# Four-layer graph network with softmax, gated and relational edge aggregation

A Trainium2 kernel in raw Bass, and a series of changes to it. Each change is traced through the code, then its result is given.

The kernel runs four message-passing layers over 3125 nodes held as 25 blocks of 128 rows, on a `rows` path with 64 edge slots per node or on a `general` path that walks the edges in tiles. In each of the first three passes of `rows` the Vector engine makes one-hot tiles chunk by chunk. The Tensor engine turns them into strips kept in `STR` and multiplies each strip by `TB`, and the Scalar engine copies each product from `bank[4 + par]` into `AGG`. The semaphores `hot_full`, `chunk_saved`, `spmm_done` and `agg_saved` order those steps. Between passes the Vector engine does the row arithmetic: `link` makes the engine wait on `dve_step` for each step passed to it, and `col_ready` with `col_done` frames a column that another engine works on.

## The inputs

The reference program's inputs, by name, type and shape:

~~~text
x: float32 [3125, 128]
src: int32 [103125]
dst: int32 [103125]
edge_type_200: int32 [103125]
edge_weight: float32 [103125]
L0_gnn_W_self: float32 [128, 128]
L0_gnn_b_self: float32 [128]
L0_gnn_W_nb: float32 [128, 128]
L0_gnn_b_nb: float32 [128]
L0_gnn_gamma: float32 [128]
L0_gnn_beta: float32 [128]
L1_gnn_mlp_w1: float32 [256, 64]
L1_gnn_mlp_b1: float32 [64]
L1_gnn_mlp_w2: float32 [64, 1]
L1_gnn_mlp_b2: float32 [1]
L1_gnn_conv_w: float32 [128, 128]
L1_gnn_conv_b: float32 [128]
L2_gnn_rel_emb: float32 [200, 128]
L2_gnn_W_lin: float32 [128, 128]
L2_gnn_W_attn: float32 [1, 128]
~~~

## The kernel

This version passes the check below. Parts that the changes do not touch are left out, as marked.

~~~python
from contextlib import ExitStack
import concourse.bass as bass
from concourse import mybir
F32 = mybir.dt.float32
BF16 = mybir.dt.bfloat16
I32 = mybir.dt.int32
ALU = mybir.AluOpType
ACT = mybir.ActivationFunctionType
AX = mybir.AxisListType
P = 128
N = 3125
F = 128
HID = 64
NREL = 200
E = 103125
B = (N + P - 1) // P
SLOT = 64
NG = -(-B // 4)
PB = (B + 1) // 2
BE = 2 * PB
CW = 16
CPB = P // CW
NCH = PB * CPB
HP, HT = 125, 825
HTP = 832
GT = 16
GC = -(-(E + SLOT) // (P * GT))
EP = GC * P * GT
ST = EP // P
AW = F + 4
AR = B * P + P
B2 = 2 * B
LN_EPS = 1e-5
EPS = 1e-9
BIG = 1e30
def build(nc, x, src, dst, etype, eweight, w_self, b_self, w_nb, b_nb, gamma, beta,
          w1, b1, w2, b2, conv_w, conv_b, rel, w_lin_t, w_attn, out):
    ctx = ExitStack()
    with ctx:
        def sb(name, shape, dt=F32):
            return ctx.enter_context(nc.sbuf_tensor(name, shape, dt))
        def sem(name):
            return ctx.enter_context(nc.semaphore(name))
        X = sb("X", [P, B, F])
        Hn = sb("Hn", [P, B, F])
        TB = sb("TB", [P, B, F])
        AGG = sb("AGG", [P, BE, F])
        STR = sb("STR", [P, 2, 2, B, P])
# ... lines 49 to 51 left out
        STC = stream[:, 0:B2 * P].bitcast(BF16).rearrange("p (a x d) -> p a x d", a=2, x=B2)
        TB3 = stream[:, B2 * P:B2 * P + 3 * B * F // 2].bitcast(BF16).rearrange("p (b w f) -> p b w f", w=3, f=F)
        inT = stream[:, 2 * B * F:2 * B * F + 4 * 4 * P].rearrange("p (a n) -> p a n", a=4)
        GB = [stream[:, i * SLOT * HID:(i + 1) * SLOT * HID] for i in range(2)]
        SB = [t.bitcast(BF16).rearrange("p (x d) -> p x d", d=P) for t in
              (stream[:, 2 * SLOT * HID:2 * SLOT * HID + B2 * P // 2], TB[:].rearrange("p b f -> p (b f)"))]
        aggf = AGG[:].rearrange("p b f -> p (b f)")
        QB = aggf[:, 0:B * HID].rearrange("p (b f) -> p b f", f=HID)
        BC = [stream[:, i * 1024:(i + 1) * 1024].bitcast(BF16) for i in range(4)]
# ... lines 61 to 65 left out
        RV = ewE[:].rearrange("p b s -> p (b s)")
        loT = sb("loT", [P, PB * P], BF16)
        hiT = sb("hiT", [P, PB * P], BF16)
        thT = sb("thT", [P, PB * P], BF16)
        W3 = sb("W3", [P, 3, PB * P], BF16)
        wT = [W3[:, i, :] for i in range(3)]
        mT = sb("mT", [P, PB * P], BF16)
        rT = sb("rT", [P, PB * P])
        LO = [sb(f"LO{i}", [P, P, CW], BF16) for i in range(4)]
        HM = [sb(f"HM{i}", [P, B2, CW], BF16) for i in range(2)]
        HW = [sb(f"HW{i}", [P, 3, B2, CW], BF16) for i in range(2)]
        HH = [HW[i // 2][:, i % 2, 0:B, :] for i in range(4)]
        VP = sb("VP", [P, B, CW])
        HR = sb("HR", [P, 2, 4 * CW], BF16)
        VR = sb("VR", [P, 2, 4 * CW])
        VPS = [VP[:], stream[:, 4096:4096 + B * CW].rearrange("p (h i) -> p h i", i=CW)]
        BR = [W3[:].rearrange("p w c -> p (w c)")[:, i * CW * P:(i + 1) * CW * P] for i in range(2)]
        free = 2 * SLOT * HID + B2 * P // 2
        PG = [t.rearrange("p (t f) -> p t f", f=HID) for t in
              (LO[2][:].rearrange("p a b -> p (a b)").bitcast(F32), LO[3][:].rearrange("p a b -> p (a b)").bitcast(F32),
               stream[:, free:free + GT * HID], aggf[:, B * HID:B * HID + GT * HID])]
        LS = [LO[i][:].rearrange("p a b -> p (a b)") for i in range(4)]
        iotaLo = sb("iotaLo", [P, P, CW], BF16)
        iotaHi = sb("iotaHi", [P, B, CW], BF16)
        iotaP = sb("iotaP", [P, 1])
        halfB = sb("halfB", [P, 1])
        slotI = sb("slotI", [P, SLOT])
        ident = sb("ident", [P, P])
# ... lines 94 to 122 left out
        tot = sb("tot", [P, B])
        scn = sb("scn", [P, B])
        rowf = sb("rowf", [P, B])
        rowI = sb("rowI", [P, B], I32)
        c1 = sb("c1", [P, BE])
        c2 = sb("c2", [P, BE])
        c3 = sb("c3", [P, BE])
        c4 = sb("c4", [P, BE])
        flagI = sb("flagI", [1, 1], I32)
        bad = sb("bad", [P, 4])
        dinv = sb("dinv", [P, B])
        dis = sb("dis", [P, B])
        dev, fac = dinv, dis
        stab = sb("stab", [P, 3, B], BF16)
        rtab = sb("rtab", [P, 3, 2], BF16)
        rcol = sb("rcol", [P, 2])
        idxA = sb("idxA", [P, GC, GT], I32)
        idxS = [sb(f"idxS{i}", [P, GT], I32) for i in range(4)]
        idxB = [sb(f"idxB{i}", [P, 1], I32) for i in range(2)]
        ZW = EP * HID // P // GT
        zrow = stream[:, 2 * B * F:2 * B * F + ZW]
        zero_l = sb("zero_l", [1, P], BF16)[:]
        zero_r = sb("zero_r", [1, B], BF16)[:]
        bank = [ctx.enter_context(nc.psum_tensor(f"bank{i}", [P, 512], F32)) for i in range(8)]
        gsrc, gdst, gtyp = (t[:].bitcast(I32)[:, 0:ST] for t in (loT, hiT, thT))
# ... lines 148 to 157 left out
        p_tab = nc.dram_tensor("p_tab", (B * P, HID), F32).ap()
        p_flat = nc.dram_tensor("p_flat", (EP, HID), F32).ap()
        lo_dram = nc.dram_tensor("lo_dram", (PB, P, P), BF16).ap()
        tl_dram = nc.dram_tensor("tl_dram", (PB, P, P), BF16).ap()
        q_tab = nc.dram_tensor("q_tab", (B * P, HID), F32).ap()
        tab = nc.dram_tensor("tab", (B * P, F), F32).ap()
        acc = nc.dram_tensor("acc", (AR, AW), F32).ap()
        seg = nc.dram_tensor("seg", (AR, 1), F32).ap()
        s_tab = nc.dram_tensor("s_tab", (B * P, 1), F32).ap()
        r_tab = nc.dram_tensor("r_tab", (2 * P, 1), F32).ap()
        strips = nc.dram_tensor("strips", (PB, P, B2 * P), BF16).ap()
# ... lines 169 to 244 left out
        CHUNKS_BEFORE = [0, 2 * NCH, 3 * NCH, None, None]
# ... lines 246 to 253 left out
        def _(sp):
# ... lines 255 to 267 left out
            sp.dma_start(p_flat.rearrange("(p k n) f -> p k (n f)", p=P, k=GT),
                         zrow[:, None, :].broadcast_to([P, GT, ZW])).then_inc(flat_zeroed, 16)
            sp.dma_start(idxA[:], src[0:EP, 0:1].rearrange("(c p t) o -> p c (t o)", p=P, t=GT)).then_inc(idx_loaded, 16)
            def rows():
                sp.wait_ge(lo_ready, 1)
                sp.dma_start(lo_dram.rearrange("k d e -> d k e"), bfE.rearrange("p (k q) s -> p k (q s)", q=2)).then_inc(lo_stored, 16)
                sp.wait_ge(lo_ready, 2)
                sp.dma_start(tl_dram.rearrange("k d e -> d k e"), bfT.rearrange("p (k q) s -> p k (q s)", q=2)).then_inc(lo_stored, 16)
                sp.wait_ge(p_ready, 1)
                sp.dma_start(p_tab.rearrange("(b p) f -> p b f", p=P), T1[:, :, 0:HID]).then_inc(p_stored, 16)
                flat = p_flat.rearrange("(c p t) f -> c p (t f)", p=P, t=GT)
                def put(c, u, k):
# ... lines 280 to 290 left out
                def broadcast(c, u):
                    sp.dma_start(BC[u], lod[bass.ds(c, 1), :].broadcast_to([P, CW * P])).then_inc(bc_got[u], 16)
                for u in range(4):
                    broadcast(u, u)
# ... lines 295 to 298 left out
                def fetch(g, k, par, first):
                    if not first:
                        sp.wait_ge(spmm_done, k + (g * PB - 1))
                    sp.dma_start(STC[:, par].rearrange("p x d -> p (x d)"),
                                 strips[bass.ds(k, 1)].rearrange("k p n -> p (k n)")).then_inc(strip_got[par], 16)
                sp.wait_ge(strip_put[0], 16 * (PB - PB // 2))
                sp.wait_ge(strip_put[1], 16 * (PB // 2))
# ... lines 306 to 316 left out
            def general():
# ... lines 318 to 321 left out
                def sums(g):
# ... lines 323 to 327 left out
                    with nc.allow_non_contiguous_dma(reason="a column of sums"):
                        sp.dma_start(c1[:, 0:B], acc[0:B * P, F:F + 1].rearrange("(b p) f -> p (b f)", p=P)).then_inc(g_sums, 16)
                sums(0)
                sp.wait_ge(p_ready, 1)
                sp.dma_start(p_tab.rearrange("(b p) f -> p b f", p=P), T1[:, :, 0:HID]).then_inc(p_stored, 16)
                sp.dma_start(q_tab.rearrange("(b p) f -> p b f", p=P), T1[:, :, HID:2 * HID]).then_inc(p_stored, 16)
                sums(1)
                sums(2)
                sp.wait_ge(g_col, 1)
                with nc.allow_non_contiguous_dma(reason="columns of the look-ups"):
                    sp.dma_start(s_tab.rearrange("(b p) o -> p (b o)", p=P), c3[:, 0:B]).then_inc(g_col_set, 16)
                    sp.dma_start(r_tab.rearrange("(b p) o -> p (b o)", p=P), rcol[:]).then_inc(g_col_set, 16)
                sums(3)
# ... lines 341 to 343 left out
            sp.wait_ge(final_ready, 1)
            sp.dma_start(out_v, T1).then_inc(out_stored, 16)
            sp.wait_ge(out_stored, 16)
        @block.gpsimd
        def _(pool):
# ... lines 349 to 361 left out
            def rows():
                pool.wait_ge(row_ready, 1)
                for arr, dstt, s in ((src, srcE, src_rows), (eweight, ewE, ew_rows), (etype, typE, typ_rows)):
                    for b in range(B):
                        pool.indirect_dma_start(out=dstt[:, b, :], out_offset=None, in_=arr,
                                                in_offset=bass.IndirectOffsetOnAxis(ap=rowI[:, b:b + 1], axis=0)).then_inc(s, 16)
                pool.wait_ge(idx_loaded, 16)
                pool.wait_ge(p_stored, 16)
                def gather(c, u, k, put):
                    if put is not None:
                        pool.wait_ge(p_put[u], put)
                    pool.tensor_copy(idxS[u][:], idxA[:, bass.ds(c, 1), :].rearrange("p c t -> p (c t)")).then_inc(idx_set, 1)
                    pool.wait_ge(idx_set, k)
                    pool.nop(nofuse=True)
                    for t in range(GT):
                        pool.indirect_dma_start(out=PG[u][:, t, :], out_offset=None, in_=p_tab,
                                                in_offset=bass.IndirectOffsetOnAxis(ap=idxS[u][:, t:t + 1], axis=0)).then_inc(p_got[u], 16)
                def slots(b, par, k, used, puts):
                    if used is not None:
                        pool.wait_ge(blk_used, used)
                    pool.tensor_copy(idxB[par][:], rowI[:, bass.ds(b, 1)]).then_inc(idx_set, 1)
                    pool.wait_ge(idx_set, k)
                    for u, n in puts:
                        pool.wait_ge(p_put[u], n)
                    pool.nop(nofuse=True)
                    pool.indirect_dma_start(out=GB[par], out_offset=None, in_=p_flat,
                                            in_offset=bass.IndirectOffsetOnAxis(ap=idxB[par][:], axis=0)).then_inc(blk_got[par], 16)
                def four(m, first, last=False):
                    k = m * 6 + 4
# ... lines 391 to 408 left out
            def general():
                def gate():
                    pool.nop(nofuse=True)
                def gather(o, t, i, s):
                    pool.indirect_dma_start(out=o, out_offset=None, in_=t,
                                            in_offset=bass.IndirectOffsetOnAxis(ap=gi[:, i:i + 1], axis=0)).then_inc(s, 16)
                pool.affine_select(out=gLow, in_=ones[:], compare_op=ALU.is_gt, fill=0.0,
                                   base=0, pattern=[[-1, P]], channel_multiplier=1).then_inc(g_low, 1)
# ... lines 417 to 435 left out
                def add_rows(g):
                    s = tile_sems[f"pass{g}"]
                    pool.wait_ge(g_tab_set, 32 * (g + 1))
                    with pool.Fori(0, ST) as t:
                        pool.wait_ge(s["staged"], t + 1)
                        gate()
                        gather(gG[:, 0:F], tab, 0, s["got"])
                        pool.wait_ge(s["ready"], t + 1)
                        gate()
                        pool.indirect_dma_start(out=acc, out_offset=bass.IndirectOffsetOnAxis(ap=gi[:, 1:2], axis=0),
                                                in_=gO, in_offset=None, compute_op=ALU.add).then_inc(s["added"], 16)
                        pool.wait_ge(s["added"], t * 16 + 16)
                        gate()
# ... lines 449 to 511 left out
            def one_pass(g):
                c0, k0 = CHUNKS_BEFORE[g], g * PB
                def chunks(k, par, first):
                    for c in range(CPB):
                        if c == 0 and not first:
                            act.wait_ge(spmm_done, k + (k0 - 1))
                        save_chunk(k, c, STR[:, par].rearrange("p q h d -> p (q h) d"), c0)
                def agg(k, par):
                    act.wait_ge(spmm_done, k + (k0 + 1))
                    act.copy(AGG[:, bass.ds(k * 2, 2), :], bank[4 + par][:, 0:2 * F].rearrange("p (q f) -> p q f", q=2)).then_inc(agg_saved, 1)
                if g >= 3:
                    with act.Fori(0, PB // 2) as m:
                        agg(m * 2, 0)
                        agg(m * 2 + 1, 1)
                    agg(PB - 1, 0)
                    return
                chunks(0, 0, True)
                chunks(1, 1, True)
                agg(0, 0)
                chunks(2, 0, False)
                agg(1, 1)
                with act.Fori(1, (PB - 1) // 2) as m:
                    chunks(m * 2 + 1, 1, False)
                    agg(m * 2, 0)
                    chunks(m * 2 + 2, 0, False)
                    agg(m * 2 + 1, 1)
                agg(PB - 1, 0)
# ... lines 539 to 588 left out
        def _(pe):
# ... lines 590 to 616 left out
            def linear(pairs):
                lins[0] += 1
                pe.wait_ge(lin_in, lins[0])
                n = len(pairs)
                for j in range(NG * n + 1):
                    if j < NG * n:
                        k = lins[1] + j
                        if k >= 2:
                            pe.wait_ge(inT_ready, k - 1)
                        for i, b in enumerate(range(4 * (j // n), min(4 * (j // n) + 4, B))):
                            m = pe.transpose(bank[k % 2][:, i * P:(i + 1) * P], pairs[j % n][0][:, b, :], ident[:])
                        m.then_inc(tp_ready, 1)
                    if j >= 1:
                        g, i = divmod(j - 1, n)
                        k, o = lins[1] + j - 1, lins[2] + g
                        if i < n - 1:
                            continue
                        pe.wait_ge(inT_ready, k + 1)
                        if o >= 2:
                            pe.wait_ge(lin_taken, o - 1)
                        for c in range(min(4, B - 4 * g)):
                            for i in range(n):
                                m = pe.matmul(bank[2 + o % 2][:, c * P:(c + 1) * P],
                                              inT[:, (k - n + 1 + i) % 4, c * P:(c + 1) * P],
                                              pairs[i][1], start=(i == 0), stop=(i == n - 1))
                        m.then_inc(lin_ready, 1)
                lins[1] += NG * n
                lins[2] += NG
# ... lines 645 to 654 left out
            def one_pass(g):
                c0, k0, parts = CHUNKS_BEFORE[g], g * PB, 3
                pe.wait_ge(pass_in, g + 1)
                def step(par, q, h):
                    o = bank[4 + par][:, q * F:(q + 1) * F]
                    if g < 3:
                        return pe.matmul(o, STR[:, par, q, h, :], TB[:, h, :], start=(h == 0), stop=(h == B - 1))
                    for w in range(3):
                        m = pe.matmul(o, STC[:, par, q * B + h, :], TB3[:, h, w, :],
                                      start=(h == 0 and w == 0), stop=(h == B - 1 and w == 2))
                    return m
                def product(k, par, first, some=range(B2)):
                    if some[0] == 0:
                        pe.wait_ge(chunk_saved, k * CPB + (c0 + CPB))
                        if not first:
                            pe.wait_ge(agg_saved, k + (k0 - 1))
                    for x in some:
                        m = step(par, x // B, x % B)
                    if some[-1] == B2 - 1:
                        m.then_inc(spmm_done, 1)
                def pair(k, par, first, before, first_sums):
                    for c in range(CPB):
                        build_chunk(k, c, c0, parts, first and c < 2)
                        if before:
                            product(k - 1, 1 - par, first_sums, range(B2 * c // CPB, B2 * (c + 1) // CPB))
                if g >= 3:
                    def hop(k, par, got, first):
                        pe.wait_ge(strip_got[par], got)
                        if not first:
                            pe.wait_ge(agg_saved, k + (k0 - 1))
                        for x in range(B2):
                            m = step(par, x // B, x % B)
                        m.then_inc(spmm_done, 1)
                    g0, g1 = (0, 0) if g == 3 else (16 * (PB - PB // 2), 16 * (PB // 2))
                    hop(0, 0, g0 + 16, True)
                    hop(1, 1, g1 + 16, True)
                    with pe.Fori(1, PB // 2) as m:
                        hop(m * 2, 0, m * 16 + (g0 + 16), False)
                        hop(m * 2 + 1, 1, m * 16 + (g1 + 16), False)
                    hop(PB - 1, 0, g0 + 16 * (PB - PB // 2), False)
                    return
                pair(0, 0, g == 0, False, False)
                pair(1, 1, False, True, True)
                pair(2, 0, False, True, True)
                with pe.Fori(1, (PB - 1) // 2) as m:
                    pair(m * 2 + 1, 1, False, True, False)
                    pair(m * 2 + 2, 0, False, True, False)
                product(PB - 1, 0, False)
            def rows():
# ... lines 704 to 730 left out
                def look_up(c, u, first):
                    pe.wait_ge(bc_hot, c + 1)
                    if not first:
                        pe.wait_ge(look_used, c - 1)
                    for i in range(CW):
                        for w in range(3):
                            m = pe.matmul(bank[u][:, i * B:(i + 1) * B], LS[u][:, i * P:(i + 1) * P], stab[:, w, :],
                                          start=(w == 0), stop=(w == 2))
                    m.then_inc(look_done, 1)
                for u in range(2):
                    look_up(u, u, True)
# ... lines 742 to 754 left out
                def add_rows(g):
                    s = tile_sems[f"pass{g}"]
                    with pe.Fori(0, ST) as t:
                        pe.wait_ge(s["staged"], t + 1)
                        pe.matmul(bank[0][:, 0:P], gA, ident[:], start=True, stop=True).then_inc(s["row"], 1)
                        pe.wait_ge(s["scaled"], t + 1)
                        pe.matmul(bank[1][:, 0:AW], gM, gG, start=True, stop=True).then_inc(s["summed"], 1)
# ... lines 762 to 776 left out
        def _(v):
            n = [0, 0]
            def link(ins):
                n[0] += 1
                ins.then_inc(dve_step, 1)
                v.wait_ge(dve_step, n[1] + n[0])
            def tt(o, a, b, op):
                link(v.tensor_tensor(o, a, b, op))
            def ts(o, a, s1, s2, op0, op1=ALU.bypass):
                link(v.tensor_scalar(o, a, s1, s2, op0, op1) if s2 is not None else v.tensor_scalar(o, a, s1, None, op0))
            def red(o, a, op):
                link(v.tensor_reduce(o, a, AX.X, op))
            def bcb(c):
                return c[:, :, None].broadcast_to([P, B, F])
            def row(r):
                return r[:, None, :].broadcast_to([P, B, F])
            cols = [0]
            def ask_column():
                cols[0] += 1
                v.wait_ge(col_done, cols[0])
            def rstd(scale, add):
                n[0] += 1
                v.tensor_scalar(c1[:, 0:B], c1[:, 0:B], scale, add, ALU.mult, ALU.add).then_inc(dve_step, 1)
                v.wait_ge(dve_step, n[1] + n[0])
                v.nop().then_inc(col_ready, 1)
                ask_column()
                link(v.reciprocal(c2[:, 0:B], c2[:, 0:B]))
            def ask(ins):
                link(ins)
                v.nop().then_inc(col_ready, 1)
                ask_column()
            def centred(o, i):
                red(c3[:, 0:B], i, ALU.add)
                ts(c3[:, 0:B], c3[:, 0:B], 1.0 / F, None, ALU.mult)
                tt(o, i, bcb(c3[:, 0:B]), ALU.subtract)
                tt(T2, o, o, ALU.mult)
                red(c1[:, 0:B], T2, ALU.add)
# ... lines 814 to 838 left out
            def hist(c, u, wait):
# ... lines 840 to 843 left out
                v.tensor_tensor(HH[u][0:HP], dhi[0:HP, None, bass.ds(c * CW, CW)].broadcast_to([HP, B, CW]),
                                iotaLo[0:HP, 0:B, :], ALU.is_equal).then_inc(hist_full, 1)
            for u in range(4):
                hist(u, u, None)
# ... lines 848 to 866 left out
            n[0] += 1
            v.tensor_tensor(bad[:, 0:1], bad[:, 0:1], bad[:, 2:3], ALU.add).then_inc(dve_step, 1)
            v.wait_ge(dve_step, n[0])
            v.nop().then_inc(bad_ready, 1)
            v.wait_ge(bad_summed, 1)
            v.tensor_scalar(flagI[0:1, 0:1], bank[2][0:1, 0:1], 0.0, None, ALU.is_equal).then_inc(flag_ready, 1)
            tt(maskE[:], slotI[:, None, :].broadcast_to([P, BE, SLOT]), deg[:, :, None].broadcast_to([P, BE, SLOT]), ALU.is_lt)
            v.wait_ge(x_loaded, 16)
# ... lines 875 to 877 left out
            def turned(fn):
                turns[0] += 1
                v.wait_ge(tout_ready, turns[0])
                for b4 in range(4):
                    w = min(512, PB * P - b4 * 512)
                    fn(slice(b4 * 512, b4 * 512 + w), bank[b4][:, 0:w])
                v.nop().then_inc(tout_used, 1)
            def turn_in():
                v.nop().then_inc(tin_ready, 1)
            def split3(cols, a):
                link(v.tensor_copy(wT[0][:, cols], a))
# ... lines 889 to 892 left out
            def chunk(k, c, c0, first, weights, parts):
# ... lines 894 to 897 left out
                v.tensor_tensor(HM[u][:], hiT[:, None, at].broadcast_to([P, B2, CW]),
                                iotaLo[:, 0:B2, :], ALU.is_equal).then_inc(dve_step, 1)
                n[0] += 1
                v.tensor_tensor(LO[u][:], loT[:, None, at].broadcast_to([P, P, CW]), iotaLo[:], ALU.is_equal)
                v.wait_ge(dve_step, n[1] + n[0])
                v.tensor_tensor(HW[u][:, 0:parts], HM[u][:, None, :, :].broadcast_to([P, parts, B2, CW]),
                                weights[:, :, None, at].broadcast_to([P, parts, B2, CW]), ALU.mult).then_inc(hot_full, 1)
            def one_pass(g):
                v.nop().then_inc(pass_in, 1)
                if g < 3:
                    c0 = CHUNKS_BEFORE[g]
                    for c in range(CPB):
                        chunk(0, c, c0, g == 0 and c < 2, W3[:], 3)
                    with v.Fori(1, PB) as k:
                        n[1] = k * CPB - CPB
                        for c in range(CPB):
                            chunk(k, c, c0, False, W3[:], 3)
                    n[1] = 0
                    n[0] += NCH - 2 * CPB
                v.wait_ge(agg_saved, (g + 1) * PB)
            outs = [0]
            def linear(o, bias):
                v.nop().then_inc(lin_in, 1)
                for g in range(NG):
                    k, m = outs[0], min(4, B - 4 * g)
                    v.wait_ge(lin_ready, k + 1)
                    got = bank[2 + k % 2][:, 0:m * P].rearrange("p (b f) -> p b f", f=F)
                    if bias is None:
                        i = v.tensor_copy(o[:, 4 * g:4 * g + m, :], got)
                    else:
                        i = v.tensor_tensor(o[:, 4 * g:4 * g + m, :], got, bias[:, None, :].broadcast_to([P, m, F]), ALU.add)
                    i.then_inc(lin_taken, 1)
                    outs[0] += 1
                v.wait_ge(lin_taken, outs[0])
            A = AGG[:, 0:B, :]
            def l0_output():
                tt(T2, A, A, ALU.mult)
                red(c1[:, 0:B], T2, ALU.add)
                v.nop().then_inc(col_ready, 1)
                ask_column()
                tt(c2[:, 0:B], c2[:, 0:B], c4[:, 0:B], ALU.mult)
                ts(c2[:, 0:B], c2[:, 0:B], EPS, None, ALU.add)
                link(v.reciprocal(c2[:, 0:B], c2[:, 0:B]))
                tt(c2[:, 0:B], c2[:, 0:B], c4[:, 0:B], ALU.mult)
                tt(A, A, bcb(c2[:, 0:B]), ALU.mult)
                v.wait_ge(w_loaded, 16 * 17)
                tt(bias0[:, 0, :], bias0[:, 0, :], bias0[:, 1, :], ALU.add)
                linear(T1, bias0[:, 0, :])
                centred(T1, T1)
                link(v.tensor_copy(dev[:], c1[:, 0:B]))
                tt(c3[:, 0:B], c3[:, 0:B], c3[:, 0:B], ALU.mult)
                link(v.scalar_tensor_tensor(out=c1[:, 0:B], in0=c3[:, 0:B], scalar=float(F), in1=dev[:],
                                            op0=ALU.mult, op1=ALU.add))
                v.nop().then_inc(col_ready, 1)
                ask_column()
                ts(c2[:, 0:B], c2[:, 0:B], 0.5, EPS, ALU.mult, ALU.add)
                link(v.reciprocal(c2[:, 0:B], c2[:, 0:B]))
                ts(fac[:], c2[:, 0:B], 0.5, None, ALU.mult)
                tt(dev[:], dev[:], fac[:], ALU.mult)
                tt(c1[:, 0:B], dev[:], fac[:], ALU.mult)
                rstd(1.0 / F, LN_EPS)
                tt(c2[:, 0:B], c2[:, 0:B], fac[:], ALU.mult)
                tt(T1, T1, bcb(c2[:, 0:B]), ALU.mult)
                tt(T1, T1, row(gam_s[:]), ALU.mult)
                tt(T1, T1, row(bet_s[:]), ALU.add)
                tt(X[:], X[:], T1, ALU.add)
            def l1_project():
                norm_in()
                link(v.memset(bias1[:, 0:HID], 0.0))
                linear(T1, bias1[:])
                v.nop().then_inc(p_ready, 1)
            def l1_output():
                tt(A, A, TB[:], ALU.add)
                tt(A, A, bcb(dinv[:]), ALU.mult)
                linear(T1, biasc[:])
                tt(X[:], X[:], T1, ALU.add)
            def l2_columns():
                norm_in()
                tt(T1, Hn[:], row(wat_s[:]), ALU.mult)
                red(c3[:, 0:B], T1, ALU.add)
            def l2_types():
                v.wait_ge(w_loaded, 16 * 17)
                tt(T2[:, 0, :], rel_s[:, 0, :], wat_s[:], ALU.mult)
                red(rcol[:, 0:1], T2[:, 0, :], ALU.add)
                link(v.memset(rcol[:, 1:2], 0.0))
                tt(T2[0:NREL - P, 1, :], rel_s[0:NREL - P, 1, :], wat_s[0:NREL - P, :], ALU.mult)
                red(rcol[0:NREL - P, 1:2], T2[0:NREL - P, 1, :], ALU.add)
            def parts3(tab, col):
                for k in range(3):
                    link(v.tensor_copy(tab[:, k, :], col))
                    if k < 2:
                        tt(col, col, tab[:, k, :], ALU.subtract)
# ... lines 990 to 992 left out
            def l3_input():
                norm_in()
                ts(c1[:, 0:B], deg[:, 0:B], 1.0, None, ALU.max)
                v.nop().then_inc(col_ready, 1)
                ask_column()
                link(v.reciprocal(c2[:, 0:B], c2[:, 0:B]))
# ... lines 999 to 1010 left out
            def l3_output():
                tt(A, A, bcb(dis[:]), ALU.mult)
                tt(Hn[:], Hn[:], A, ALU.add)
                link(v.scalar_tensor_tensor(out=T1, in0=Hn[:], scalar=1.0 / 3.0, in1=X[:], op0=ALU.mult, op1=ALU.add))
                v.nop().then_inc(final_ready, 1)
            def rows():
                v.wait_ge(src_rows, 16 * B)
                link(v.memset(srcE[:, B:BE, :], 0))
                ts(tmpI, srcE[:], P - 1, None, ALU.bitwise_and)
                link(v.tensor_copy(tmpE, tmpI))
                turn_in()
                link(v.tensor_copy(bfE, tmpI))
                v.nop().then_inc(lo_ready, 1)
                turned(lambda c, a: link(v.tensor_copy(loT[:, c], a)))
                ts(tmpI, srcE[:], 7, None, ALU.logical_shift_right)
                link(v.tensor_copy(tmpE, tmpI))
                turn_in()
                turned(lambda c, a: link(v.tensor_scalar(hiT[:, c], a, halfB[:, 0:1], None, ALU.add)))
                turn_in()
                turned(lambda c, a: link(v.tensor_copy(mT[:, c], a)))
                v.wait_ge(ew_rows, 16 * B)
                link(v.memset(ewE[:, B:BE, :], 0.0))
                ts(tmpE, maskE[:], 1.0, BIG, ALU.subtract, ALU.mult)
                tt(wE, ewE[:], maskE[:], ALU.mult)
                tt(wE, wE, tmpE, ALU.add)
                red(c1[:], wE, ALU.max)
                ask(v.tensor_tensor(wE, wE, c1[:, :, None].broadcast_to([P, BE, SLOT]), ALU.subtract))
                tt(wE, wE, maskE[:], ALU.mult)
                turn_in()
                red(c4[:], wE, ALU.add)
                ts(c4[:], c4[:], 0.5, None, ALU.max)
                link(v.reciprocal(c4[:], c4[:]))
                turned(split3)
                v.wait_ge(lo_stored, 16)
                one_pass(0)
                l0_output()
                v.wait_ge(typ_rows, 16 * B)
                link(v.memset(typE[:, B:BE, :], 0))
                ts(tmpI, typE[:], P - 1, None, ALU.bitwise_and)
                link(v.tensor_copy(bfT, tmpI))
                v.nop().then_inc(lo_ready, 1)
                ts(tmpI, typE[:], 7, None, ALU.logical_shift_right)
                link(v.tensor_copy(tmpE, tmpI))
                turn_in()
                turned(lambda c, a: link(v.tensor_copy(thT[:, c], a)))
                v.wait_ge(lo_stored, 32)
                l2_types()
                parts3(rtab, rcol[:])
                l1_project()
                link(v.tensor_copy(QB, T1[:, :, HID:2 * HID]))
                v.nop().then_inc(q_saved, 1)
                v.wait_ge(p_stored, 16)
                link(v.memset(wE, 0.0))
                def slots(par):
                    return GB[par].rearrange("p (s f) -> p s f", f=HID)
                def half(k, q, got, first):
                    for c in range(4 * q, 4 * q + 4):
                        chunk(k, c, NCH, False, mT[:, None, :], 1)
# ... lines 1069 to 1076 left out
                def types(k, c):
                    v.wait_ge(br_got[c % 2], k * (16 * CPB // 2) + 16 * (c // 2 + 1))
                    v.tensor_scalar(BR[c % 2], BR[c % 2], iotaP[:, 0:1], None, ALU.is_equal).then_inc(br_hot, 1)
                def take(k, q):
                    at = bass.ds(k * P + q * (4 * CW), 4 * CW)
# ... lines 1082 to 1084 left out
                    tt(VR[:], bank[4 + q][:, 0:8 * CW].rearrange("p (i h) -> p h i", h=2), HR[:], ALU.mult)
                    v.nop().then_inc(br_taken, 1)
                    tt(RV[:, at], VR[:, 0, :], VR[:, 1, :], ALU.add)
                def logits(b, par):
                    v.wait_ge(blk_gelu, b + 1)
                    link(v.tensor_tensor(slots(par), slots(par), w2_s[:, None, :].broadcast_to([P, SLOT, HID]), ALU.mult))
                    link(v.tensor_reduce(wE[:, bass.ds(b, 1), :].rearrange("p b s -> p (b s)"), slots(par), AX.X, ALU.add))
                    v.nop().then_inc(blk_used, 1)
                half(0, 0, 16, True)
                half(0, 1, 16, False)
                STEPS = CPB + 2 * 5
# ... lines 1096 to 1108 left out
                logits(B - 1, 0)
                v.nop().then_inc(col_ready, 1)
                ask_column()
                tt(wE, wE, maskE[:], ALU.mult)
                turn_in()
                red(c1[:], wE, ALU.add)
                rstd(1.0, 1.0)
                link(v.tensor_copy(dinv[:], c2[:, 0:B]))
                v.wait_ge(strip_put[0], 16 * (PB - PB // 2))
                v.wait_ge(strip_put[1], 16 * (PB // 2))
                tt(TB[:], Hn[:], bcb(dinv[:]), ALU.mult)
                turned(split3)
                one_pass(1)
                l1_output()
                l2_columns()
                parts3(stab, c3[:, 0:B])
                v.nop().then_inc(s_ready, 1)
                def low(j, u, k, first):
                    v.wait_ge(bc_got[u], k)
                    if not first:
                        v.wait_ge(look_done, j - 1)
                    v.tensor_scalar(LS[u % 2], BC[u], iotaP[:, 0:1], None, ALU.is_equal).then_inc(bc_hot, 1)
                def high(j, u):
                    n[0] += 1
                    v.tensor_tensor(HM[u % 2][:, 0:B, :], hiT[:, None, bass.ds(j * CW, CW)].broadcast_to([P, B, CW]),
                                    iotaHi[:], ALU.is_equal).then_inc(dve_step, 1)
                def pick(c, u):
                    v.wait_ge(look_done, c + 1)
                    v.tensor_tensor(VPS[u % 2], bank[u % 2][:, 0:CW * B].rearrange("p (i h) -> p h i", h=B),
                                    HM[u % 2][:, 0:B, :], ALU.mult).then_inc(look_used, 1)
                def sum_up(c, u):
                    v.wait_ge(look_used, c + 1)
                    v.wait_ge(dve_step, n[1] + n[0])
                    n[0] += 1
                    v.tensor_reduce(rT[:, bass.ds(c * CW, CW)], VPS[u % 2].rearrange("p h i -> p i h"),
                                    AX.X, ALU.add).then_inc(dve_step, 1)
                low(0, 0, 16, True)
                high(0, 0)
                low(1, 1, 16, True)
                high(1, 1)
                v.wait_ge(dve_step, n[0])
                pick(0, 0)
                for j in (2, 3):
                    low(j, j, 16, False)
                    sum_up(j - 2, j)
                    high(j, j)
                    pick(j - 1, j - 1)
                n0 = n[0]
                with v.Fori(1, NCH // 4) as i:
                    n[1] = (i - 1) * 8
                    for u in range(4):
                        low(i * 4 + u, u, i * 16 + 16, False)
                        sum_up(i * 4 + (u - 2), u)
                        high(i * 4 + u, u)
                        pick(i * 4 + (u - 1), u + 3)
                    assert n[0] - n0 == 8
                n[1] = 0
                n[0] = n0 + 8 * (NCH // 4 - 1)
                sum_up(NCH - 2, 0)
                pick(NCH - 1, 1)
                sum_up(NCH - 1, 1)
                v.wait_ge(dve_step, n[0])
                tt(rT[:], rT[:], RV, ALU.add)
                v.nop().then_inc(col_ready, 1)
                ask_column()
                tt(rT[:], rT[:], mT[:], ALU.mult)
                link(v.tensor_copy(wT[0][:], rT[:]))
                tt(rT[:], rT[:], wT[0][:], ALU.subtract)
                link(v.tensor_copy(wT[1][:], rT[:]))
                tt(rT[:], rT[:], wT[1][:], ALU.subtract)
                link(v.tensor_copy(wT[2][:], rT[:]))
                link(v.tensor_copy(TB[:], Hn[:]))
                one_pass(2)
                l2_output()
# ... lines 1183 to 1189 left out
            def general():
                def tile_loop(steps, body):
                    n0 = n[0]
                    with v.Fori(0, ST) as t:
                        n[1] = t * steps
                        body(t)
                        assert n[0] - n0 == steps, n[0] - n0
                    n[1] = 0
                    n[0] = n0 + steps * ST
                def at(a, t):
                    return a[:, bass.ds(t, 1)]
                v.wait_ge(g_loaded, 64)
                link(v.tensor_copy(gdstF, gdst))
                link(v.memset(zeros, -BIG))
                v.nop().then_inc(g_seg_in, 1)
                v.wait_ge(g_low, 1)
                ts(gc[:, 5:6], iotaP[:], float(B * P), None, ALU.add)
                def first(t):
# ... lines 1208 to 1211 left out
                    link(v.tensor_copy(gA, gc[:, 2:3].broadcast_to([P, P])))
                    v.tensor_copy(gB, gc[:, 3:4].broadcast_to([P, P])).then_inc(s["staged"], 1)
                    v.wait_ge(s["row"], t + 1)
                    ts(gM, bank[0][:, 0:P], gc[:, 2:3], None, ALU.is_equal)
# ... lines 1216 to 1227 left out
                    v.wait_ge(s["got"], t * 16 + 16)
                    v.tensor_tensor(gc[:, 1:2], gc[:, 0:1], gc[:, 7:8], ALU.max).then_inc(s["ready"], 1)
                    v.wait_ge(s["added"], t * 16 + 16)
                tile_loop(17, first)
# ... lines 1232 to 1236 left out
                tile_loop(1, wt0)
                v.nop().then_inc(col_ready, 1)
                ask_column()
                def add_rows(g):
                    s = tile_sems[f"pass{g}"]
                    link(v.memset(zeros, 0.0))
                    link(v.memset(gG, 0.0))
                    v.nop().then_inc(g_pass_in, 1)
                    def tile(t):
                        link(v.tensor_copy(gc[:, 2:3], at(gdstF, t)))
                        link(v.tensor_copy(gc[:, 3:4], at(gwF, t)))
                        link(v.tensor_copy(gi[:, 0:1], at(gsrc, t)))
                        link(v.tensor_copy(gi[:, 1:2], at(gadj, t)))
                        v.tensor_copy(gA, gc[:, 2:3].broadcast_to([P, P])).then_inc(s["staged"], 1)
                        v.wait_ge(s["row"], t + 1)
                        ts(gM, bank[0][:, 0:P], gc[:, 2:3], None, ALU.is_equal)
                        v.wait_ge(s["got"], t * 16 + 16)
                        link(v.tensor_scalar(gG[:, 0:F], gG[:, 0:F], gc[:, 3:4], None, ALU.mult))
                        v.tensor_copy(gG[:, F:F + 1], gc[:, 3:4]).then_inc(s["scaled"], 1)
                        v.wait_ge(s["summed"], t + 1)
                        v.tensor_copy(gO, bank[1][:, 0:AW]).then_inc(s["ready"], 1)
                        v.wait_ge(s["added"], t * 16 + 16)
                    tile_loop(6, tile)
                    v.wait_ge(g_sums, 32 * (g + 1))
                add_rows(0)
                ts(c4[:, 0:B], c1[:, 0:B], 0.5, None, ALU.max)
                link(v.reciprocal(c4[:, 0:B], c4[:, 0:B]))
                l0_output()
                l1_project()
                v.wait_ge(p_stored, 32)
                def wt1(t):
                    s = tile_sems["wt1"]
                    link(v.tensor_copy(gi[:, 0:1], at(gsrc, t)))
                    v.tensor_copy(gi[:, 1:2], at(gdst, t)).then_inc(s["staged"], 1)
                    v.wait_ge(s["got"], t * 32 + 32)
                    v.tensor_tensor(gPQ[:, 0:HID], gPQ[:, 0:HID], gPQ[:, HID:2 * HID], ALU.add).then_inc(s["row"], 1)
                    v.wait_ge(s["scaled"], t + 1)
                    tt(gG[:, 0:HID], gG[:, 0:HID], w2_s[:], ALU.mult)
                    red(at(gwF, t), gG[:, 0:HID], ALU.add)
                tile_loop(3, wt1)
                v.nop().then_inc(col_ready, 1)
                ask_column()
                add_rows(1)
# ... lines 1280 to 1285 left out
                l2_columns()
                v.nop().then_inc(g_col, 1)
                def wt2(t):
                    s = tile_sems["wt2"]
# ... lines 1290 to 1293 left out
                tile_loop(2, wt2)
                v.nop().then_inc(col_ready, 1)
                ask_column()
                link(v.tensor_copy(TB[:], Hn[:]))
# ... lines 1298 to 1310 left out
_INS = [("x", "x"), ("src", "src"), ("dst", "dst"), ("etype", "edge_type_200"), ("eweight", "edge_weight"),
# ... lines 1312 to 1315 left out
def kernel(**inputs):
# ... lines 1317 to 1328 left out
    args = [nc.dram_tensor(k, v.shape, mybir.dt.from_np(v.dtype), kind="ExternalInput").ap() for k, v in a.items()]
    out = nc.dram_tensor("out_dram", (B * P, F), F32, kind="ExternalOutput").ap()
# ... lines 1331 to 1334 left out
~~~

## The check

Each version is built for the chip and then run in the instruction-level simulator with its race detector on. The run must end, and the outputs must be finite and agree with the reference within bounds. A version can fail by a data race (a PSUM bank conflict among them), a semaphore race, a deadlock, NaN or inf, wrong values, a read of memory that it has not written, or a refusal by the build. The simulator fills memory that was never written with NaN and refuses most reads of bytes that still belong to an earlier tile.

## Change 1, to the kernel above

~~~diff
--- before.py
+++ after.py
@@ -1038,7 +1038,7 @@
                 tt(wE, wE, maskE[:], ALU.mult)
                 turn_in()
                 red(c4[:], wE, ALU.add)
-                ts(c4[:], c4[:], 0.5, None, ALU.max)
+                ts(c4[:], c4[:], 1e-30, None, ALU.max)
                 link(v.reciprocal(c4[:], c4[:]))
                 turned(split3)
                 v.wait_ge(lo_stored, 16)
@@ -1259,7 +1259,7 @@
                     tile_loop(6, tile)
                     v.wait_ge(g_sums, 32 * (g + 1))
                 add_rows(0)
-                ts(c4[:, 0:B], c1[:, 0:B], 0.5, None, ALU.max)
+                ts(c4[:, 0:B], c1[:, 0:B], 1e-30, None, ALU.max)
                 link(v.reciprocal(c4[:, 0:B], c4[:, 0:B]))
                 l0_output()
                 l1_project()
~~~

The change lowers the floor put under the sum in `c4` before its reciprocal, from 0.5 to 1e-30, in both `rows` and `general`. Two things are to be checked: whether every product with `c4` in `l0_output` stays finite for a row whose sum is zero, and whether `c4` keeps its value for each row that has at least one edge.

`B * P` is 3200 and `N` is 3125, so 75 rows stand for no node and have no edges. In `rows` the mask zeroes their weights, `red(c4[:], wE, ALU.add)` gives 0, and their rows of `A` are 0. The new floor turns that sum into 1e-30 and its reciprocal into 1e30. In `l0_output` the norm of such a row is 0, so the first product with `c4` is 0, the `EPS` line gives 1e-9, and the reciprocal gives 1e9. The second `tt(c2[:, 0:B], c2[:, 0:B], c4[:, 0:B], ALU.mult)` asks for 1e9 times 1e30. That is 1e39, above the fp32 limit of about 3.4e38, so `c2` is infinite in 75 rows. `tt(A, A, bcb(c2[:, 0:B]), ALU.mult)` then forms 0 times infinity, which is NaN.

For a row with an edge in `rows`, `c1` is the largest weight and is subtracted from it, so one exponential is 1 and the sum is at least 1. Both floors lie below that, and `c4` keeps its value there. The overflow in the empty rows decides.

Verdict: it produces NaN or inf.

Result: the version produced NaN or inf.

~~~text
NonfiniteError: c2 has 9600 nonfinite elements, 2.34375%
~~~

## Change 2, to the kernel above

~~~diff
--- before.py
+++ after.py
@@ -943,20 +943,16 @@
                 v.wait_ge(w_loaded, 16 * 17)
                 tt(bias0[:, 0, :], bias0[:, 0, :], bias0[:, 1, :], ALU.add)
                 linear(T1, bias0[:, 0, :])
-                centred(T1, T1)
-                link(v.tensor_copy(dev[:], c1[:, 0:B]))
-                tt(c3[:, 0:B], c3[:, 0:B], c3[:, 0:B], ALU.mult)
-                link(v.scalar_tensor_tensor(out=c1[:, 0:B], in0=c3[:, 0:B], scalar=float(F), in1=dev[:],
-                                            op0=ALU.mult, op1=ALU.add))
+                ts(T1, T1, 0.5, None, ALU.mult)
+                tt(T2, T1, T1, ALU.mult)
+                red(c1[:, 0:B], T2, ALU.add)
                 v.nop().then_inc(col_ready, 1)
                 ask_column()
-                ts(c2[:, 0:B], c2[:, 0:B], 0.5, EPS, ALU.mult, ALU.add)
+                ts(c2[:, 0:B], c2[:, 0:B], EPS, None, ALU.add)
                 link(v.reciprocal(c2[:, 0:B], c2[:, 0:B]))
-                ts(fac[:], c2[:, 0:B], 0.5, None, ALU.mult)
-                tt(dev[:], dev[:], fac[:], ALU.mult)
-                tt(c1[:, 0:B], dev[:], fac[:], ALU.mult)
+                tt(T1, T1, bcb(c2[:, 0:B]), ALU.mult)
+                centred(T1, T1)
                 rstd(1.0 / F, LN_EPS)
-                tt(c2[:, 0:B], c2[:, 0:B], fac[:], ALU.mult)
                 tt(T1, T1, bcb(c2[:, 0:B]), ALU.mult)
                 tt(T1, T1, row(gam_s[:]), ALU.mult)
                 tt(T1, T1, row(bet_s[:]), ALU.add)
~~~

The change makes `l0_output` halve `T1`, divide it by its norm and then centre it, in place of centring first and folding the factors in through `dev` and `fac`. Two things are to be checked: whether the value given to `rstd` is the variance of the normalised row, and whether `dinv` and `dis`, no longer written here, are written before every later read.

The old code took the sum of squares as `dev` plus 128 times the squared mean, which is the squared norm of `T1`. It formed `fac` as 0.5 / (0.5 · norm + `EPS`) and scaled `dev` by `fac` twice. The new code halves `T1`, so its norm is 0.5 · norm, and multiplies by 1 / (0.5 · norm + `EPS`). The row is thus scaled by the same `fac`. Centring is linear, so `centred(T1, T1)` leaves in `c1` the sum of the old deviations' squares times `fac` squared. `rstd(1.0 / F, LN_EPS)` divides that sum by 128, which gives the variance of the normalised row. There is still one `ask_column` for the norm and one inside `rstd`, in that order.

`dev` and `fac` are `dinv` and `dis`. In `rows`, `link(v.tensor_copy(dinv[:], c2[:, 0:B]))` fills all of `dinv` before `TB` and `l1_output` read it. `dis` is read in `l3_output`; its later write, and that of `dinv` in `general`, are in lines left out. The kernel above left layer-0 values in both tiles, useless as later scales, so that kernel, which passes, already depends on those later writes, and the dropped writes fed no later read.

Verdict: it passes the check.

Result: the version passed the check.

## Change 3, to the kernel above

~~~diff
--- before.py
+++ after.py
@@ -935,10 +935,8 @@
                 red(c1[:, 0:B], T2, ALU.add)
                 v.nop().then_inc(col_ready, 1)
                 ask_column()
-                tt(c2[:, 0:B], c2[:, 0:B], c4[:, 0:B], ALU.mult)
                 ts(c2[:, 0:B], c2[:, 0:B], EPS, None, ALU.add)
                 link(v.reciprocal(c2[:, 0:B], c2[:, 0:B]))
-                tt(c2[:, 0:B], c2[:, 0:B], c4[:, 0:B], ALU.mult)
                 tt(A, A, bcb(c2[:, 0:B]), ALU.mult)
                 v.wait_ge(w_loaded, 16 * 17)
                 tt(bias0[:, 0, :], bias0[:, 0, :], bias0[:, 1, :], ALU.add)
~~~

The change removes from `l0_output` the two multiplications of `c2` by `c4`, so that `A` is divided by its unscaled norm plus `EPS`. Two things are to be checked: whether `EPS` stays negligible beside the unscaled norm of every row with edges, so that the quotient is unchanged, and whether a row of `A` that is all zeros stays finite through the reciprocal.

`c4` is the reciprocal of the softmax sum s. The kernel above computes c4 / (norm · c4 + `EPS`), which equals 1 / (norm + s · `EPS`); the new code computes 1 / (norm + `EPS`). In `rows` the largest weight of each row is subtracted before the exponential, so a row with an edge holds one term equal to 1. Its 64 slots then keep s between 1 and 64. The unscaled norm is therefore never smaller than the scaled one, and `EPS` weighs no more beside it than it did before. The two denominators differ by at most 63e-9, so the quotient `A` over its norm is unchanged wherever the norm is far above that, as it is for a weighted sum of 128 features with one weight of 1 unless its terms cancel.

A row of zeros gives `c1` of 0 and a norm of 0. The `EPS` line makes 1e-9, the reciprocal is 1e9, and 0 times 1e9 is 0, so the row is finite. The two dropped calls went through `link`, which counts `n[0]` as it emits, so later waits on `dve_step` still match the increments, and the `ask_column` order is untouched.

Verdict: it passes the check.

Result: the version passed the check.
